# A change to a kernel

A Trainium2 kernel in raw Bass. Each change is traced through the code before it is run; then its result is given, and at the end why.

## The inputs

From the reference program:

~~~python
kernel_name = 'mk_cond_resid_d1_seqx_r4_b29770'
_drawn_inputs = setup_inputs
def setup_inputs(seed: int=0):
    np.random.seed(seed)
    _w = jnp.asarray
    def _rec_inputs():
        import jax
        import jax.numpy as jnp
        _rk = jax.random.key(seed)
        x = -0.000125 + 0.9999 * jax.random.normal(jax.random.fold_in(_rk, 1), (8, 256, 256), jnp.float32)
        _lenS = 256 - jax.random.randint(jax.random.fold_in(_rk, 7), (8,), 0, max(1, 256 // 4) + 1, jnp.int32)
        _lenS2 = 256 - jax.random.randint(jax.random.fold_in(_rk, 8), (8,), 0, max(1, 256 // 4) + 1, jnp.int32)
        cond_1024 = -0.00493535 + 1.00056 * jax.random.normal(jax.random.fold_in(_rk, 11), (8, 256), jnp.float32)
        return (x, cond_1024)
    x, cond_1024 = _rec_inputs()
    def _L0_cond_setup():
        import jax, jax.numpy as jnp
        import numpy as np
        def _lstm(x, h0, Wx, Wh, b):
            H = h0.shape[1]
            xW = jnp.einsum('ntd,dk->ntk', x, Wx) + b
            c0 = jnp.zeros_like(h0)
            def step(carry, xw_t):
                prev_h, prev_c = carry
                a = xw_t + prev_h @ Wh
                i = jax.nn.sigmoid(a[:, :H])
                f = jax.nn.sigmoid(a[:, H:2 * H])
                o = jax.nn.sigmoid(a[:, 2 * H:3 * H])
                g = jnp.tanh(a[:, 3 * H:])
                next_c = f * prev_c + i * g
                next_h = o * jnp.tanh(next_c)
                return ((next_h, next_c), next_h)
            _, hs = jax.lax.scan(step, (h0, c0), jnp.swapaxes(xW, 0, 1))
            return jnp.swapaxes(hs, 0, 1)
        key = jax.random.key(seed)
        k_x, k_h0, k_wx, k_wh = jax.random.split(key, 4)
        N, T, D, H = (64, 128, 256, 256)
        x = jax.random.normal(k_x, (N, T, D), dtype=jnp.float32)
        h0 = jax.random.normal(k_h0, (N, H), dtype=jnp.float32)
        Wx = jax.random.normal(k_wx, (D, 4 * H), dtype=jnp.float32) / jnp.sqrt(jnp.float32(D))
        Wh = jax.random.normal(k_wh, (H, 4 * H), dtype=jnp.float32) / jnp.sqrt(jnp.float32(H))
        b = jnp.zeros((4 * H,), dtype=jnp.float32)
        return {'x': x, 'h0': h0, 'Wx': Wx, 'Wh': Wh, 'b': b}
    _L0_cond_all = _L0_cond_setup()
    _L0_cond_in = {k: v for k, v in _L0_cond_all.items() if k in ('Wx', 'Wh', 'b')}
    del _L0_cond_all
    return {'x': x, 'cond_1024': cond_1024, 'L0_cond_Wx': _L0_cond_in['Wx'], 'L0_cond_Wh': _L0_cond_in['Wh'], 'L0_cond_b': _L0_cond_in['b']}
def setup_inputs(seed=0):
    import zlib
    import numpy as np
    out = dict(_drawn_inputs(seed))
    spreads = {'L0_cond_b': (0.0, 0.1)}
    factors = {'cond_1024': 4.727}
    for name, (base, spread) in spreads.items():
        noise = np.random.default_rng([zlib.crc32(name.encode()), seed]).standard_normal(out[name].shape)
        drawn = base * np.exp(spread * noise) if base else spread * noise
        out[name] = jnp.asarray(drawn.astype(out[name].dtype))
    for name, factor in factors.items():
        out[name] = (out[name] * factor).astype(out[name].dtype)
    return out
~~~

## The kernel

This version passes the check below.

~~~python
from contextlib import ExitStack
import concourse.bass as bass
from concourse import mybir
F32 = mybir.dt.float32
ALU = mybir.AluOpType
ACT = mybir.ActivationFunctionType
def lstm_residual_kernel(nc, x, cond, Wx, Wh, b, out):
    N, T, D = x.shape
    HID = cond.shape[1]
    P = 128
    U = 32
    NJ = P // U
    NC = HID // P
    NM = 4 * NC
    I, F, O, G = range(4)
    BLOCK = P // N
    NBLK = T // BLOCK
    BODY = 4
    KEPT = 4
    TURNS = BLOCK // KEPT
    W = KEPT * N
    LEAD = 2
    FIRST = BLOCK + LEAD
    BANKS = 6
    STEP = 2 * BANKS * N
    assert D == HID and NC == 2 and T % BLOCK == 0
    PLACE = {(F, 0): 0, (I, 0): 2, (G, 0): 3, (F, 1): 4, (I, 1): 6, (G, 1): 7, (O, 0): 8, (O, 1): 10}
    GAIN = {I: 1.0, F: 1.0, O: 1.0, G: 2.0}
    H_AT = NC * P
    H0_AT = NC * FIRST * N
    B_AT = H0_AT + NC * N
    x_steps = x.rearrange("n t d -> t n d")
    out_steps = out.rearrange("n t d -> t n d")
    with ExitStack() as ctx:
        def sb(name, shape, dt=F32):
            return ctx.enter_context(nc.sbuf_tensor(name, shape, dt))
        def pb(name):
            return ctx.enter_context(nc.psum_tensor(name, [P, 512], F32))
        def sem(name):
            return ctx.enter_context(nc.semaphore(name))
        wx = sb("wx", [P, NC, 4 * HID])
        wh = sb("wh", [P, NC, 4 * HID])
        wx_piece = [sb(f"wx_piece{s}", [P, P]) for s in range(KEPT)]
        b_in = sb("b_in", [NM, P])
        bias = sb("bias", [P, NM])
        ident = sb("ident", [P, P])
        cond_in = sb("cond_in", [N, HID])
        x_first = sb("x_first", [P, D])
        x_lead = sb("x_lead", [LEAD * N, D])
        x_rows = sb("x_rows", [P, D])
        xT_first = sb("xT_first", [P, NC, FIRST * N])
        xT = sb("xT", [P, NC, P])
        xproj_lead = sb("xproj_lead", [P, LEAD, STEP])
        xproj = [sb(f"xproj{i}", [P, BLOCK, STEP]) for i in range(2)]
        y = sb("y", [P, NBLK, D])
        y_last = sb("y_last", [W, D])
        h = sb("h", [P, NC, KEPT, N])
        hist = sb("hist", [P, NC, BLOCK, N])
        f_gate = sb("f_gate", [P, NC, N])
        o_gate = sb("o_gate", [P, NC, N])
        scan = sb("scan", [P, NC, 2, 3 * N])
        states = sb("states", [P, NC, 3 * N])
        tanh_c = sb("tanh_c", [P, NC, N])
        gates_ps = ctx.enter_context(nc.psum_tensor("gates_ps", [P, BANKS, 512], F32))
        proj_ps = pb("proj_ps")
        turn_ps = pb("turn_ps")
        def preact(t, bank, count):
            at = N * ((t - 1) % KEPT)
            return gates_ps[:, bank, 0:2 * W].rearrange("p (g w) -> p g w", w=W)[:, 0:count, at:at + N]
        def scan_by(c):
            return scan[:, c, 0, :].rearrange("p (n e) -> p e n", e=3)
        def scan_add(c):
            return scan[:, c, 1, :].rearrange("p (n e) -> p e n", e=3)
        def i_and_g(c):
            flat = scan[:, c, :, :].rearrange("p k e -> p (k e)")
            return flat[:, 2:2 + 2 * (3 * N - 2)].rearrange("p (g e) -> p g e", g=2)[:, :, 0:3 * N - 2:3]
        def c_of(c):
            return states[:, c, :].rearrange("p (n e) -> p e n", e=3)[:, 2, :]
        def projected(t):
            if t < LEAD:
                return xproj_lead[:, t, :]
            return xproj[(t - LEAD) // BLOCK % 2][:, (t - LEAD) % BLOCK, :]
        wx_loaded = [sem(f"wx_loaded{c}") for c in range(NC)]
        wh_loaded = sem("wh_loaded")
        b_loaded = sem("b_loaded")
        cond_loaded = sem("cond_loaded")
        x_first_loaded = sem("x_first_loaded")
        x_rows_loaded = sem("x_rows_loaded")
        y_loaded = sem("y_loaded")
        piece_loaded = [sem(f"piece_loaded{s}") for s in range(KEPT)]
        y_stored = sem("y_stored")
        ident_set = sem("ident_set")
        zeros_set = sem("zeros_set")
        bias_set = sem("bias_set")
        wh_scaled = sem("wh_scaled")
        x_turned = sem("x_turned")
        xT_ready = sem("xT_ready")
        piece_done = sem("piece_done")
        xproj_ready = sem("xproj_ready")
        early_seeded = sem("early_seeded")
        late_seeded = sem("late_seeded")
        f_done = [sem(f"f_done{c}") for c in range(NC)]
        ig_done = [sem(f"ig_done{c}") for c in range(NC)]
        o_done = [sem(f"o_done{c}") for c in range(NC)]
        f_ready = [sem(f"f_ready{c}") for c in range(NC)]
        scan_ready = [sem(f"scan_ready{c}") for c in range(NC)]
        c_ready = [sem(f"c_ready{c}") for c in range(NC)]
        factors_ready = [sem(f"factors_ready{c}") for c in range(NC)]
        h_ready = [sem(f"h_ready{c}") for c in range(NC)]
        hist_ready = sem("hist_ready")
        h_turned = sem("h_turned")
        y_ready = sem("y_ready")
        block = ctx.enter_context(nc.Block())
        @block.sync
        def _(sp):
            def load_window(w):
                w = min(w, NBLK - 1)
                t0 = BLOCK * w + LEAD
                t1 = min(t0 + BLOCK, T)
                sp.dma_start(x_rows[0:(t1 - t0) * N, :], x_steps[t0:t1]).then_inc(x_rows_loaded, 16)
            def load_piece(i):
                m, c = divmod(i % (NM * NC), NC)
                sp.dma_start(wx_piece[i % KEPT][:, :], Wx[P * c:P * (c + 1), P * m:P * (m + 1)]
                             ).then_inc(piece_loaded[i % KEPT], 16)
            sp.dma_start(x_first[:, :], x_steps[0:BLOCK]).then_inc(x_first_loaded, 16)
            sp.dma_start(x_lead[:, :], x_steps[BLOCK:FIRST]).then_inc(x_first_loaded, 16)
            sp.dma_start(cond_in[:, :], cond[:, :]).then_inc(cond_loaded, 16)
            sp.dma_start(b_in[:, :], b.rearrange("(m p) -> m p", p=P)).then_inc(b_loaded, 16)
            sp.dma_start(wh[:, 1, :], Wh[P:2 * P, :]).then_inc(wh_loaded, 16)
            load_window(1)
            for i in range(KEPT):
                load_piece(i)
            sp.wait_ge(zeros_set, 1)
            sp.dma_start(y[W:P, 0, :], x_steps[0:BLOCK - KEPT]).then_inc(y_loaded, 16)
            for k in range(1, NBLK):
                sp.dma_start(y[:, k, :], x_steps[BLOCK * k - KEPT:BLOCK * (k + 1) - KEPT]).then_inc(y_loaded, 16)
            sp.dma_start(y_last[:, :], x_steps[T - KEPT:T]).then_inc(y_loaded, 16)
            for k in range(NBLK):
                for s in range(BLOCK):
                    t = BLOCK * k + s
                    if t + KEPT < T:
                        sp.wait_ge(piece_done, NM + t + 1)
                        load_piece(t + KEPT)
                    if s == 1:
                        sp.wait_ge(x_turned, k + 2)
                        load_window(k + 2)
                    if s == 6 and k == 1:
                        sp.wait_ge(y_ready, 1)
                        sp.dma_start(out_steps[0:BLOCK - KEPT], y[W:P, 0, :]).then_inc(y_stored, 16)
                    if s == 6 and k > 1:
                        sp.wait_ge(y_ready, k)
                        sp.dma_start(out_steps[BLOCK * (k - 1) - KEPT:BLOCK * k - KEPT], y[:, k - 1, :]
                                     ).then_inc(y_stored, 16)
            sp.wait_ge(y_ready, NBLK)
            sp.dma_start(out_steps[T - BLOCK - KEPT:T - KEPT], y[:, NBLK - 1, :]).then_inc(y_stored, 16)
            sp.wait_ge(y_ready, NBLK + 1)
            sp.dma_start(out_steps[T - KEPT:T], y_last[:, :]).then_inc(y_stored, 16)
            sp.wait_ge(y_stored, 16 * (NBLK + 1))
        @block.gpsimd
        def _(pool):
            nc.gpsimd.memset(ident[:, :], 0.0).then_inc(ident_set, 1)
            pool.wait_ge(ident_set, 1)
            nc.gpsimd.affine_select(out=ident[:, :], in_=ident[:, :], compare_op=ALU.not_equal, fill=1.0,
                                    base=0, pattern=[[-1, P]], channel_multiplier=1).then_inc(ident_set, 1)
        @block.scalar
        def _(act):
            for c in range(NC):
                act.dma_start(wx[:, c, :], Wx[P * c:P * (c + 1), :]).then_inc(wx_loaded[c], 16)
            act.dma_start(wh[:, 0, :], Wh[0:P, :]).then_inc(wh_loaded, 16)
            def seed(t, banks, done):
                if t < LEAD:
                    act.wait_ge(xproj_ready, BLOCK)
                elif (t - LEAD) % BLOCK == 0:
                    act.wait_ge(xproj_ready, BLOCK * ((t - LEAD) // BLOCK + 1))
                at = N * ((t - 1) % KEPT)
                places = projected(t).rearrange("p (r g n) -> p r g n", g=2, n=N)
                nc.scalar.copy(gates_ps[:, banks, 0:2 * W].rearrange("p r (g w) -> p r g w", w=W)[:, :, :, at:at + N],
                               places[:, banks, :, :]).then_inc(done, 1)
            def keep_h(group):
                for c in range(NC):
                    act.wait_ge(h_ready[c], KEPT * (group + 1) + 1)
                if group % TURNS == TURNS - 1:
                    act.wait_ge(h_turned, group // TURNS + 1)
                at = KEPT * ((group + 1) % TURNS)
                nc.scalar.copy(hist[:, :, at:at + KEPT, :].rearrange("p c t n -> p c (t n)"),
                               h[:, :, :, :].rearrange("p c t n -> p c (t n)")).then_inc(hist_ready, KEPT)
            early, late = slice(0, 3), slice(3, BANKS)
            def forget(t, c):
                act.wait_ge(f_done[c], t + 1)
                nc.scalar.activation(f_gate[:, c:c + 1, :], preact(t, 2 * c, 1), ACT.Sigmoid).then_inc(f_ready[c], 1)
            def enter(t, c):
                act.wait_ge(ig_done[c], t + 1)
                nc.scalar.activation(i_and_g(c), preact(t, 2 * c + 1, 2), ACT.Sigmoid).then_inc(scan_ready[c], 1)
            def output(t, c):
                act.wait_ge(o_done[c], t + 1)
                return nc.scalar.activation(o_gate[:, c:c + 1, :], preact(t, 4 + c, 1), ACT.Sigmoid)
            def cell(t, c):
                act.wait_ge(c_ready[c], t + 1)
                return nc.scalar.activation(tanh_c[:, c, :], c_of(c), ACT.Tanh)
            seed(0, early, early_seeded)
            seed(0, late, late_seeded)
            for t in range(T):
                if t and t % KEPT == 0:
                    keep_h(t // KEPT - 1)
                forget(t, 0)
                enter(t, 0)
                forget(t, 1)
                if t + 1 < T:
                    seed(t + 1, early, early_seeded)
                enter(t, 1)
                cell(t, 0)
                output(t, 0).then_inc(factors_ready[0], 1)
                output(t, 1)
                cell(t, 1).then_inc(factors_ready[1], 1)
                if t + 1 < T:
                    seed(t + 1, late, late_seeded)
        @block.vector
        def _(dve):
            def copy_proj(count, m, to, steps, ps, start):
                q, c = divmod(m, NC)
                at = N * PLACE[q, c]
                dve.wait_ge(piece_done, count)
                return nc.vector.tensor_scalar(to[:, 0:steps, at:at + N],
                                               ps[:, start * N:(start + steps) * N].rearrange("p (t n) -> p t n", n=N),
                                               GAIN[q], bias[:, m:m + 1], ALU.mult, ALU.add)
            def copy_xT(count):
                dve.wait_ge(x_turned, count)
                nc.vector.tensor_copy(xT[:, :, :].rearrange("p c r -> p (c r)"), turn_ps[:, 0:NC * P]
                                      ).then_inc(xT_ready, BLOCK)
            def add_x(k):
                dve.wait_ge(h_turned, k + 1)
                nc.vector.tensor_tensor(y[:, k, :], turn_ps[:, H_AT:H_AT + NC * P], y[:, k, :], ALU.add).then_inc(y_ready, 1)
            def step(t):
                def keep(c):
                    dve.wait_ge(f_ready[c], t + 1)
                    nc.vector.tensor_tensor(scan_add(c)[:, 2, :], f_gate[:, c, :], c_of(c), ALU.mult).then_inc(scan_ready[c], 1)
                def new_c(c):
                    dve.wait_ge(scan_ready[c], 2 * (t + 1))
                    nc.vector.tensor_tensor_scan(states[:, c, :], scan[:, c, 0, :], scan[:, c, 1, :], 0.0, ALU.mult, ALU.add
                                                 ).then_inc(c_ready[c], 1)
                def hidden(c):
                    dve.wait_ge(factors_ready[c], t + 1)
                    nc.vector.tensor_tensor(h[:, c, t % KEPT, :], o_gate[:, c, :], tanh_c[:, c, :], ALU.mult
                                            ).then_inc(h_ready[c], 1)
                keep(0)
                new_c(0)
                keep(1)
                new_c(1)
                hidden(0)
                hidden(1)
            nc.vector.memset(y[0:W, 0, :], 0.0).then_inc(zeros_set, 1)
            nc.vector.memset(states[:, :, :], 0.0).then_inc(zeros_set, 1)
            for c in range(NC):
                nc.vector.memset(scan_by(c)[:, 0, :], 0.0).then_inc(zeros_set, 1)
                nc.vector.memset(scan_by(c)[:, 1, :], 2.0).then_inc(zeros_set, 1)
                nc.vector.memset(scan_add(c)[:, 1, :], -1.0).then_inc(zeros_set, 1)
            nc.vector.memset(h[:, :, 0:KEPT - 1, :], 0.0).then_inc(zeros_set, 1)
            nc.vector.memset(hist[:, :, 0:KEPT, :], 0.0).then_inc(zeros_set, 1)
            for tile in (xproj_lead, *xproj):
                nc.vector.memset(tile[:, :, :], 0.0).then_inc(zeros_set, 1)
            dve.wait_ge(x_turned, 1)
            nc.vector.tensor_copy(xT_first[:, :, :].rearrange("p c r -> p (c r)"), turn_ps[:, 0:H0_AT]
                                  ).then_inc(xT_ready, BLOCK)
            nc.vector.tensor_scalar(bias[:, 0:NC * G], turn_ps[:, B_AT:B_AT + NC * G], GAIN[I], None, ALU.mult
                                    ).then_inc(bias_set, 1)
            nc.vector.tensor_scalar(bias[:, NC * G:NM], turn_ps[:, B_AT + NC * G:B_AT + NM], GAIN[G], None, ALU.mult
                                    ).then_inc(bias_set, 1)
            for c in range(NC):
                nc.vector.tensor_scalar(h[:, c, KEPT - 1, :], turn_ps[:, H0_AT + N * c:H0_AT + N * (c + 1)], 1.0, None,
                                        ALU.mult).then_inc(h_ready[c], 1)
            dve.wait_ge(bias_set, 2)
            dve.wait_ge(zeros_set, 13)
            first_ps = [proj_ps, *(gates_ps[:, i, :] for i in range(BANKS)), turn_ps]
            for m in range(NM):
                copy_proj(m + 1, m, xproj_lead, LEAD, first_ps[m], 0)
                copy_proj(m + 1, m, xproj[0], BLOCK, first_ps[m], LEAD).then_inc(xproj_ready, NC)
            dve.wait_ge(wh_loaded, 16 * NC)
            nc.vector.tensor_scalar(wh[:, :, G * HID:4 * HID], wh[:, :, G * HID:4 * HID], 2.0, None, ALU.mult
                                    ).then_inc(wh_scaled, 1)
            copy_xT(2)
            for k in range(NBLK):
                for s in range(BLOCK):
                    step(BLOCK * k + s)
                    if s % NC == NC - 1:
                        m = s // NC
                        copy_proj(NM + BLOCK * k + s + 1, m, xproj[(k + 1) % 2], BLOCK, proj_ps, 0).then_inc(xproj_ready, NC)
                    if s == BLOCK - 1:
                        copy_xT(k + 3)
                    if s == 2 and k >= 1:
                        if k == 1:
                            dve.wait_ge(y_loaded, 16 * (NBLK + 1))
                        add_x(k - 1)
            add_x(NBLK - 1)
            dve.wait_ge(h_turned, NBLK + 1)
            nc.vector.tensor_tensor(y_last[:, :], proj_ps[0:W, 0:NC * P], y_last[:, :], ALU.add).then_inc(y_ready, 1)
        @block.tensor
        def _(pe):
            def turn_x():
                for c in range(NC):
                    last = nc.tensor.transpose(turn_ps[:, P * c:P * (c + 1)], x_rows[:, P * c:P * (c + 1)], ident[:, :])
                last.then_inc(x_turned, 1)
            def turn_h():
                for c in range(NC):
                    last = nc.tensor.transpose(turn_ps[:, H_AT + P * c:H_AT + P * (c + 1)],
                                               hist[:, c, :, :].rearrange("p t n -> p (t n)"), ident[:, :])
                last.then_inc(h_turned, 1)
            def recur(c, q, to, z0=0, z1=KEPT, cols=U):
                bank, at = PLACE[q, to] // 2, W * (PLACE[q, to] % 2) + N * z0
                for j in range(P // cols):
                    col = HID * q + P * to + cols * j
                    last = nc.tensor.matmul(gates_ps[cols * j:cols * (j + 1), bank, at:at + N * (z1 - z0)],
                                            wh[:, c, col:col + cols], h[:, c, z0:z1, :].rearrange("p t n -> p (t n)"),
                                            start=False, stop=(c == NC - 1), skip_group_check=True)
                return last
            def step(t0, t, s):
                z = s % KEPT
                one = ((z - 1) % KEPT, (z - 1) % KEPT + 1)
                pe.wait_ge(h_ready[0], t + (s + 1))
                pe.wait_ge(early_seeded, t + (s + 1))
                for q in (F, I, G):
                    recur(0, q, 0)
                recur(0, F, 1)
                pe.wait_ge(h_ready[1], t + (s + 1))
                recur(1, F, 0, *one).then_inc(f_done[0], 1)
                recur(1, I, 0, *one)
                recur(1, G, 0, *one).then_inc(ig_done[0], 1)
                recur(1, F, 1).then_inc(f_done[1], 1)
                pe.wait_ge(late_seeded, t + (s + 1))
                for q in (I, G):
                    recur(0, q, 1)
                recur(1, I, 1, *one)
                recur(1, G, 1, *one).then_inc(ig_done[1], 1)
                for c in range(NC):
                    last = recur(c, O, 0)
                last.then_inc(o_done[0], 1)
                recur(0, O, 1, *((1, KEPT) if z == 0 else (0, z)))
                recur(1, O, 1).then_inc(o_done[1], 1)
                c = s % NC
                if c == 0:
                    pe.wait_ge(xproj_ready, t + (BLOCK + s))
                if s == 0:
                    pe.wait_ge(xT_ready, t0 + 2 * BLOCK)
                pe.wait_ge(piece_loaded[z], 4 * t + 16 * (s // KEPT + 1))
                last = nc.tensor.matmul(proj_ps[:, 0:P], wx_piece[z][:, :], xT[:, c, :], start=(c == 0), stop=(c == NC - 1),
                                        skip_group_check=True)
                last.then_inc(piece_done, 1)
            def warm_up(count):
                for _ in range(count):
                    nc.tensor.matmul(gates_ps[:, BANKS - 1, 0:P], ident[:, :], ident[:, :], start=True, stop=True)
            pe.wait_ge(ident_set, 2)
            warm_up(12)
            pe.wait_ge(x_first_loaded, 32)
            for c in range(NC):
                at = FIRST * N * c
                nc.tensor.transpose(turn_ps[:, at:at + P], x_first[:, P * c:P * (c + 1)], ident[:, :])
                nc.tensor.transpose(turn_ps[:, at + P:at + FIRST * N], x_lead[:, P * c:P * (c + 1)],
                                    ident[0:LEAD * N, 0:LEAD * N])
            pe.wait_ge(cond_loaded, 16)
            for c in range(NC):
                nc.tensor.transpose(turn_ps[:, H0_AT + N * c:H0_AT + N * (c + 1)], cond_in[:, P * c:P * (c + 1)],
                                    ident[0:N, 0:N])
            pe.wait_ge(b_loaded, 16)
            nc.tensor.transpose(turn_ps[:, B_AT:B_AT + NM], b_in[:, :], ident[0:NM, 0:NM]).then_inc(x_turned, 1)
            warm_up(4)
            pe.wait_ge(xT_ready, 1)
            pe.wait_ge(bias_set, 2)
            for c in range(NC):
                pe.wait_ge(h_ready[c], 1)
            first_ps = [proj_ps, *(gates_ps[:, i, :] for i in range(BANKS)), turn_ps]
            for c in range(NC):
                pe.wait_ge(wx_loaded[c], 16)
                for m in range(NM):
                    last = nc.tensor.matmul(first_ps[m][:, 0:FIRST * N], wx[:, c, P * m:P * (m + 1)], xT_first[:, c, :],
                                            start=(c == 0), stop=(c == NC - 1), skip_group_check=True)
                    if c == NC - 1:
                        last.then_inc(piece_done, 1)
            pe.wait_ge(xproj_ready, BLOCK)
            pe.wait_ge(x_rows_loaded, 16)
            turn_x()
            pe.wait_ge(wh_scaled, 1)
            with pe.Fori(0, T, BLOCK) as t0:
                with pe.Fori(t0, t0 + BLOCK, BODY) as t:
                    for s in range(BODY):
                        step(t0, t, s)
                pe.wait_ge(hist_ready, t0 + (BLOCK - KEPT))
                turn_h()
                pe.wait_ge(x_rows_loaded, t0 + 2 * BLOCK)
                turn_x()
            for c in range(NC):
                pe.wait_ge(h_ready[c], T + 1)
            pe.wait_ge(xproj_ready, BLOCK * (NBLK + 1))
            for c in range(NC):
                last = nc.tensor.transpose(proj_ps[0:W, P * c:P * (c + 1)], h[:, c, :, :].rearrange("p t n -> p (t n)"),
                                           ident[:, :])
            last.then_inc(h_turned, 1)
_INS = ['x', 'cond_1024', 'L0_cond_Wx', 'L0_cond_Wh', 'L0_cond_b']
_OUTS = [((8, 256, 256), 'float32')]
def kernel(**inputs):
    import numpy as _np
    import concourse.bacc as _bacc
    from concourse import mybir as _mybir
    from concourse.bass_utils import run_bass_kernel_spmd as _run
    nc = _bacc.Bacc("TRN2", target_bir_lowering=False, num_devices=1)
    arrays, args = {}, []
    for name in _INS:
        a = _np.ascontiguousarray(inputs[name])
        arrays[f"in_{name}_dram"] = a
        args.append(nc.dram_tensor(f"in_{name}_dram", a.shape, _mybir.dt.from_np(a.dtype), kind="ExternalInput").ap())
    for i, (shape, dtype) in enumerate(_OUTS):
        dt = _mybir.dt.from_np(_np.dtype(dtype))
        args.append(nc.dram_tensor(f"out_{i}_dram", shape, dt, kind="ExternalOutput").ap())
    lstm_residual_kernel(nc, *args)
    r = _run(nc, [arrays], core_ids=[0])
    got = tuple(r.results[0][f"out_{i}_dram"] for i in range(len(_OUTS)))
    return got[0]
~~~

## The check

Each version is built for the chip and then run in the instruction-level simulator with its race detector on. The run must end, and the outputs must be finite and agree with the reference within bounds. A version can fail by a data race, a semaphore race, a deadlock, NaN or inf, wrong values, a read of memory that it has not written, or a refusal by the build. The simulator fills memory that was never written with NaN and refuses most reads of bytes that still belong to an earlier tile.

## Change 1, to the kernel above

~~~diff
--- before.py
+++ after.py
@@ -16,9 +16,10 @@
     BLOCK = P // N
     NBLK = T // BLOCK
     BODY = 4
-    KEPT = 4
-    TURNS = BLOCK // KEPT
-    W = KEPT * N
+    NBODY = T // BODY
+    QUAD = BODY * N
+    PER = BLOCK // BODY
+    W = QUAD
     LEAD = 2
     FIRST = BLOCK + LEAD
     BANKS = 6
@@ -40,7 +41,7 @@
             return ctx.enter_context(nc.semaphore(name))
         wx = sb("wx", [P, NC, 4 * HID])
         wh = sb("wh", [P, NC, 4 * HID])
-        wx_piece = [sb(f"wx_piece{s}", [P, P]) for s in range(KEPT)]
+        wx_piece = [sb(f"wx_piece{s}", [P, P]) for s in range(BODY)]
         b_in = sb("b_in", [NM, P])
         bias = sb("bias", [P, NM])
         ident = sb("ident", [P, P])
@@ -49,13 +50,14 @@
         x_lead = sb("x_lead", [LEAD * N, D])
         x_rows = sb("x_rows", [P, D])
         xT_first = sb("xT_first", [P, NC, FIRST * N])
+        x_quad = sb("x_quad", [QUAD, D])
         xT = sb("xT", [P, NC, P])
+        xT_next = sb("xT_next", [P, NC, P])
+        signal = sb("signal", [1, T])
         xproj_lead = sb("xproj_lead", [P, LEAD, STEP])
         xproj = [sb(f"xproj{i}", [P, BLOCK, STEP]) for i in range(2)]
-        y = sb("y", [P, NBLK, D])
-        y_last = sb("y_last", [W, D])
-        h = sb("h", [P, NC, KEPT, N])
-        hist = sb("hist", [P, NC, BLOCK, N])
+        y = sb("y", [QUAD, NBODY, D])
+        h = sb("h", [P, NC, BODY, N])
         f_gate = sb("f_gate", [P, NC, N])
         o_gate = sb("o_gate", [P, NC, N])
         scan = sb("scan", [P, NC, 2, 3 * N])
@@ -65,7 +67,7 @@
         proj_ps = pb("proj_ps")
         turn_ps = pb("turn_ps")
         def preact(t, bank, count):
-            at = N * ((t - 1) % KEPT)
+            at = N * ((t - 1) % BODY)
             return gates_ps[:, bank, 0:2 * W].rearrange("p (g w) -> p g w", w=W)[:, 0:count, at:at + N]
         def scan_by(c):
             return scan[:, c, 0, :].rearrange("p (n e) -> p e n", e=3)
@@ -86,19 +88,21 @@
         cond_loaded = sem("cond_loaded")
         x_first_loaded = sem("x_first_loaded")
         x_rows_loaded = sem("x_rows_loaded")
-        y_loaded = sem("y_loaded")
-        piece_loaded = [sem(f"piece_loaded{s}") for s in range(KEPT)]
+        x_quad_loaded = sem("x_quad_loaded")
+        y_loaded = [sem(f"y_loaded{i}") for i in range(4)]
+        piece_loaded = [sem(f"piece_loaded{s}") for s in range(BODY)]
         y_stored = sem("y_stored")
         ident_set = sem("ident_set")
         zeros_set = sem("zeros_set")
         bias_set = sem("bias_set")
         wh_scaled = sem("wh_scaled")
         x_turned = sem("x_turned")
-        xT_ready = sem("xT_ready")
+        xT_first_set = sem("xT_first_set")
+        x_copied = sem("x_copied")
+        piece_go = sem("piece_go")
         piece_done = sem("piece_done")
         xproj_ready = sem("xproj_ready")
-        early_seeded = sem("early_seeded")
-        late_seeded = sem("late_seeded")
+        seeded = sem("seeded")
         f_done = [sem(f"f_done{c}") for c in range(NC)]
         ig_done = [sem(f"ig_done{c}") for c in range(NC)]
         o_done = [sem(f"o_done{c}") for c in range(NC)]
@@ -107,83 +111,91 @@
         c_ready = [sem(f"c_ready{c}") for c in range(NC)]
         factors_ready = [sem(f"factors_ready{c}") for c in range(NC)]
         h_ready = [sem(f"h_ready{c}") for c in range(NC)]
-        hist_ready = sem("hist_ready")
         h_turned = sem("h_turned")
         y_ready = sem("y_ready")
         block = ctx.enter_context(nc.Block())
         @block.sync
         def _(sp):
-            def load_window(w):
-                w = min(w, NBLK - 1)
-                t0 = BLOCK * w + LEAD
-                t1 = min(t0 + BLOCK, T)
-                sp.dma_start(x_rows[0:(t1 - t0) * N, :], x_steps[t0:t1]).then_inc(x_rows_loaded, 16)
+            def load_quad(g):
+                t0 = FIRST + BLOCK + BODY * g
+                t0, t1 = (t0, min(t0 + BODY, T)) if t0 < T else (T - BODY, T)
+                sp.dma_start(x_quad[0:(t1 - t0) * N, :], x_steps[t0:t1]).then_inc(x_quad_loaded, 16)
+            def load_y(w):
+                sp.dma_start(y[:, w, :], x_steps[BODY * w:BODY * (w + 1)]).then_inc(y_loaded[w % 4], 16)
+            def store_y(w):
+                sp.wait_ge(y_ready, w + 1)
+                sp.dma_start(out_steps[BODY * w:BODY * (w + 1)], y[:, w, :]).then_inc(y_stored, 16)
             def load_piece(i):
                 m, c = divmod(i % (NM * NC), NC)
-                sp.dma_start(wx_piece[i % KEPT][:, :], Wx[P * c:P * (c + 1), P * m:P * (m + 1)]
-                             ).then_inc(piece_loaded[i % KEPT], 16)
+                sp.dma_start(wx_piece[i % BODY][:, :], Wx[P * c:P * (c + 1), P * m:P * (m + 1)]
+                             ).then_inc(piece_loaded[i % BODY], 16)
             sp.dma_start(x_first[:, :], x_steps[0:BLOCK]).then_inc(x_first_loaded, 16)
             sp.dma_start(x_lead[:, :], x_steps[BLOCK:FIRST]).then_inc(x_first_loaded, 16)
             sp.dma_start(cond_in[:, :], cond[:, :]).then_inc(cond_loaded, 16)
             sp.dma_start(b_in[:, :], b.rearrange("(m p) -> m p", p=P)).then_inc(b_loaded, 16)
             sp.dma_start(wh[:, 1, :], Wh[P:2 * P, :]).then_inc(wh_loaded, 16)
-            load_window(1)
-            for i in range(KEPT):
+            sp.dma_start(x_rows[:, :], x_steps[FIRST:FIRST + BLOCK]).then_inc(x_rows_loaded, 16)
+            for i in range(BODY):
                 load_piece(i)
-            sp.wait_ge(zeros_set, 1)
-            sp.dma_start(y[W:P, 0, :], x_steps[0:BLOCK - KEPT]).then_inc(y_loaded, 16)
-            for k in range(1, NBLK):
-                sp.dma_start(y[:, k, :], x_steps[BLOCK * k - KEPT:BLOCK * (k + 1) - KEPT]).then_inc(y_loaded, 16)
-            sp.dma_start(y_last[:, :], x_steps[T - KEPT:T]).then_inc(y_loaded, 16)
-            for k in range(NBLK):
-                for s in range(BLOCK):
-                    t = BLOCK * k + s
-                    if t + KEPT < T:
+            load_quad(0)
+            load_y(0)
+            load_y(1)
+            for w in range(NBODY):
+                for s in range(BODY):
+                    t = BODY * w + s
+                    if t + BODY < T:
                         sp.wait_ge(piece_done, NM + t + 1)
-                        load_piece(t + KEPT)
-                    if s == 1:
-                        sp.wait_ge(x_turned, k + 2)
-                        load_window(k + 2)
-                    if s == 6 and k == 1:
-                        sp.wait_ge(y_ready, 1)
-                        sp.dma_start(out_steps[0:BLOCK - KEPT], y[W:P, 0, :]).then_inc(y_stored, 16)
-                    if s == 6 and k > 1:
-                        sp.wait_ge(y_ready, k)
-                        sp.dma_start(out_steps[BLOCK * (k - 1) - KEPT:BLOCK * k - KEPT], y[:, k - 1, :]
-                                     ).then_inc(y_stored, 16)
-            sp.wait_ge(y_ready, NBLK)
-            sp.dma_start(out_steps[T - BLOCK - KEPT:T - KEPT], y[:, NBLK - 1, :]).then_inc(y_stored, 16)
-            sp.wait_ge(y_ready, NBLK + 1)
-            sp.dma_start(out_steps[T - KEPT:T], y_last[:, :]).then_inc(y_stored, 16)
-            sp.wait_ge(y_stored, 16 * (NBLK + 1))
+                        load_piece(t + BODY)
+                    if s == 0 and w + 2 < NBODY:
+                        load_y(w + 2)
+                    if s == 2 and w > 0:
+                        store_y(w - 1)
+                    if s == 2 and w + 1 < NBODY:
+                        sp.wait_ge(x_turned, w + 3)
+                        load_quad(w + 1)
+            store_y(NBODY - 1)
+            sp.wait_ge(y_stored, 16 * NBODY)
         @block.gpsimd
         def _(pool):
             nc.gpsimd.memset(ident[:, :], 0.0).then_inc(ident_set, 1)
             pool.wait_ge(ident_set, 1)
             nc.gpsimd.affine_select(out=ident[:, :], in_=ident[:, :], compare_op=ALU.not_equal, fill=1.0,
                                     base=0, pattern=[[-1, P]], channel_multiplier=1).then_inc(ident_set, 1)
+            for w in range(NBODY):
+                for s in range(BODY):
+                    t = BODY * w + s
+                    if s == 2:
+                        pool.wait_ge(x_quad_loaded, 16 * (w + 1))
+                        if w > 0:
+                            pool.wait_ge(y_ready, w)
+                    if t % NC == 0:
+                        pool.wait_ge(xproj_ready, BLOCK + t)
+                    pool.wait_ge(piece_loaded[s], 16 * (w + 1))
+                    if t % BLOCK == 0:
+                        pool.wait_ge(x_copied, t + 1)
+                    if t % BLOCK == 0 and t > 0:
+                        pool.wait_ge(piece_done, NM + t)
+                        nc.gpsimd.tensor_copy(xT[:, :, :], xT_next[:, :, :]).then_inc(piece_go, 1)
+                    else:
+                        nc.gpsimd.memset(signal[:, t:t + 1], 0.0).then_inc(piece_go, 1)
         @block.scalar
         def _(act):
             for c in range(NC):
                 act.dma_start(wx[:, c, :], Wx[P * c:P * (c + 1), :]).then_inc(wx_loaded[c], 16)
             act.dma_start(wh[:, 0, :], Wh[0:P, :]).then_inc(wh_loaded, 16)
-            def seed(t, banks, done):
+            def seed(t, banks):
                 if t < LEAD:
                     act.wait_ge(xproj_ready, BLOCK)
                 elif (t - LEAD) % BLOCK == 0:
                     act.wait_ge(xproj_ready, BLOCK * ((t - LEAD) // BLOCK + 1))
-                at = N * ((t - 1) % KEPT)
+                at = N * ((t - 1) % BODY)
                 places = projected(t).rearrange("p (r g n) -> p r g n", g=2, n=N)
-                nc.scalar.copy(gates_ps[:, banks, 0:2 * W].rearrange("p r (g w) -> p r g w", w=W)[:, :, :, at:at + N],
-                               places[:, banks, :, :]).then_inc(done, 1)
-            def keep_h(group):
-                for c in range(NC):
-                    act.wait_ge(h_ready[c], KEPT * (group + 1) + 1)
-                if group % TURNS == TURNS - 1:
-                    act.wait_ge(h_turned, group // TURNS + 1)
-                at = KEPT * ((group + 1) % TURNS)
-                nc.scalar.copy(hist[:, :, at:at + KEPT, :].rearrange("p c t n -> p c (t n)"),
-                               h[:, :, :, :].rearrange("p c t n -> p c (t n)")).then_inc(hist_ready, KEPT)
+                return nc.scalar.copy(gates_ps[:, banks, 0:2 * W].rearrange("p r (g w) -> p r g w", w=W)[:, :, :, at:at + N],
+                                      places[:, banks, :, :])
+            def copy_quad(w):
+                act.wait_ge(x_turned, w + 3)
+                nc.scalar.copy(xT_next[:, :, QUAD * (w % PER):QUAD * (w % PER + 1)],
+                               turn_ps[:, 0:NC * QUAD].rearrange("p (c r) -> p c r", c=NC)).then_inc(x_copied, BODY)
             early, late = slice(0, 3), slice(3, BANKS)
             def forget(t, c):
                 act.wait_ge(f_done[c], t + 1)
@@ -197,23 +209,23 @@
             def cell(t, c):
                 act.wait_ge(c_ready[c], t + 1)
                 return nc.scalar.activation(tanh_c[:, c, :], c_of(c), ACT.Tanh)
-            seed(0, early, early_seeded)
-            seed(0, late, late_seeded)
+            seed(0, early)
+            seed(0, late).then_inc(seeded, 1)
             for t in range(T):
-                if t and t % KEPT == 0:
-                    keep_h(t // KEPT - 1)
+                if t % BODY == BODY - 1:
+                    copy_quad(t // BODY)
                 forget(t, 0)
                 enter(t, 0)
                 forget(t, 1)
                 if t + 1 < T:
-                    seed(t + 1, early, early_seeded)
+                    seed(t + 1, early)
                 enter(t, 1)
                 cell(t, 0)
                 output(t, 0).then_inc(factors_ready[0], 1)
                 output(t, 1)
                 cell(t, 1).then_inc(factors_ready[1], 1)
                 if t + 1 < T:
-                    seed(t + 1, late, late_seeded)
+                    seed(t + 1, late).then_inc(seeded, 1)
         @block.vector
         def _(dve):
             def copy_proj(count, m, to, steps, ps, start):
@@ -223,13 +235,10 @@
                 return nc.vector.tensor_scalar(to[:, 0:steps, at:at + N],
                                                ps[:, start * N:(start + steps) * N].rearrange("p (t n) -> p t n", n=N),
                                                GAIN[q], bias[:, m:m + 1], ALU.mult, ALU.add)
-            def copy_xT(count):
-                dve.wait_ge(x_turned, count)
-                nc.vector.tensor_copy(xT[:, :, :].rearrange("p c r -> p (c r)"), turn_ps[:, 0:NC * P]
-                                      ).then_inc(xT_ready, BLOCK)
-            def add_x(k):
-                dve.wait_ge(h_turned, k + 1)
-                nc.vector.tensor_tensor(y[:, k, :], turn_ps[:, H_AT:H_AT + NC * P], y[:, k, :], ALU.add).then_inc(y_ready, 1)
+            def add_x(w):
+                dve.wait_ge(y_loaded[w % 4], 16 * (w // 4 + 1))
+                dve.wait_ge(h_turned, w + 2)
+                nc.vector.tensor_tensor(y[:, w, :], turn_ps[0:QUAD, H_AT:H_AT + D], y[:, w, :], ALU.add).then_inc(y_ready, 1)
             def step(t):
                 def keep(c):
                     dve.wait_ge(f_ready[c], t + 1)
@@ -240,7 +249,7 @@
                                                  ).then_inc(c_ready[c], 1)
                 def hidden(c):
                     dve.wait_ge(factors_ready[c], t + 1)
-                    nc.vector.tensor_tensor(h[:, c, t % KEPT, :], o_gate[:, c, :], tanh_c[:, c, :], ALU.mult
+                    nc.vector.tensor_tensor(h[:, c, t % BODY, :], o_gate[:, c, :], tanh_c[:, c, :], ALU.mult
                                             ).then_inc(h_ready[c], 1)
                 keep(0)
                 new_c(0)
@@ -248,28 +257,26 @@
                 new_c(1)
                 hidden(0)
                 hidden(1)
-            nc.vector.memset(y[0:W, 0, :], 0.0).then_inc(zeros_set, 1)
             nc.vector.memset(states[:, :, :], 0.0).then_inc(zeros_set, 1)
             for c in range(NC):
                 nc.vector.memset(scan_by(c)[:, 0, :], 0.0).then_inc(zeros_set, 1)
                 nc.vector.memset(scan_by(c)[:, 1, :], 2.0).then_inc(zeros_set, 1)
                 nc.vector.memset(scan_add(c)[:, 1, :], -1.0).then_inc(zeros_set, 1)
-            nc.vector.memset(h[:, :, 0:KEPT - 1, :], 0.0).then_inc(zeros_set, 1)
-            nc.vector.memset(hist[:, :, 0:KEPT, :], 0.0).then_inc(zeros_set, 1)
+            nc.vector.memset(h[:, :, 0:BODY - 1, :], 0.0).then_inc(zeros_set, 1)
             for tile in (xproj_lead, *xproj):
                 nc.vector.memset(tile[:, :, :], 0.0).then_inc(zeros_set, 1)
             dve.wait_ge(x_turned, 1)
             nc.vector.tensor_copy(xT_first[:, :, :].rearrange("p c r -> p (c r)"), turn_ps[:, 0:H0_AT]
-                                  ).then_inc(xT_ready, BLOCK)
+                                  ).then_inc(xT_first_set, 1)
             nc.vector.tensor_scalar(bias[:, 0:NC * G], turn_ps[:, B_AT:B_AT + NC * G], GAIN[I], None, ALU.mult
                                     ).then_inc(bias_set, 1)
             nc.vector.tensor_scalar(bias[:, NC * G:NM], turn_ps[:, B_AT + NC * G:B_AT + NM], GAIN[G], None, ALU.mult
                                     ).then_inc(bias_set, 1)
             for c in range(NC):
-                nc.vector.tensor_scalar(h[:, c, KEPT - 1, :], turn_ps[:, H0_AT + N * c:H0_AT + N * (c + 1)], 1.0, None,
+                nc.vector.tensor_scalar(h[:, c, BODY - 1, :], turn_ps[:, H0_AT + N * c:H0_AT + N * (c + 1)], 1.0, None,
                                         ALU.mult).then_inc(h_ready[c], 1)
             dve.wait_ge(bias_set, 2)
-            dve.wait_ge(zeros_set, 13)
+            dve.wait_ge(zeros_set, 11)
             first_ps = [proj_ps, *(gates_ps[:, i, :] for i in range(BANKS)), turn_ps]
             for m in range(NM):
                 copy_proj(m + 1, m, xproj_lead, LEAD, first_ps[m], 0)
@@ -277,34 +284,32 @@
             dve.wait_ge(wh_loaded, 16 * NC)
             nc.vector.tensor_scalar(wh[:, :, G * HID:4 * HID], wh[:, :, G * HID:4 * HID], 2.0, None, ALU.mult
                                     ).then_inc(wh_scaled, 1)
-            copy_xT(2)
+            dve.wait_ge(x_turned, 2)
+            nc.vector.tensor_copy(xT[:, :, :].rearrange("p c r -> p (c r)"), turn_ps[:, 0:NC * P]).then_inc(x_copied, 1)
             for k in range(NBLK):
                 for s in range(BLOCK):
                     step(BLOCK * k + s)
                     if s % NC == NC - 1:
                         m = s // NC
                         copy_proj(NM + BLOCK * k + s + 1, m, xproj[(k + 1) % 2], BLOCK, proj_ps, 0).then_inc(xproj_ready, NC)
-                    if s == BLOCK - 1:
-                        copy_xT(k + 3)
-                    if s == 2 and k >= 1:
-                        if k == 1:
-                            dve.wait_ge(y_loaded, 16 * (NBLK + 1))
-                        add_x(k - 1)
-            add_x(NBLK - 1)
-            dve.wait_ge(h_turned, NBLK + 1)
-            nc.vector.tensor_tensor(y_last[:, :], proj_ps[0:W, 0:NC * P], y_last[:, :], ALU.add).then_inc(y_ready, 1)
+                    if s % BODY == 0 and (k or s):
+                        add_x(PER * k + s // BODY - 1)
+            add_x(NBODY - 1)
         @block.tensor
         def _(pe):
             def turn_x():
                 for c in range(NC):
                     last = nc.tensor.transpose(turn_ps[:, P * c:P * (c + 1)], x_rows[:, P * c:P * (c + 1)], ident[:, :])
                 last.then_inc(x_turned, 1)
-            def turn_h():
+            def turn_quad():
                 for c in range(NC):
-                    last = nc.tensor.transpose(turn_ps[:, H_AT + P * c:H_AT + P * (c + 1)],
-                                               hist[:, c, :, :].rearrange("p t n -> p (t n)"), ident[:, :])
-                last.then_inc(h_turned, 1)
-            def recur(c, q, to, z0=0, z1=KEPT, cols=U):
+                    last = nc.tensor.transpose(turn_ps[:, QUAD * c:QUAD * (c + 1)], x_quad[:, P * c:P * (c + 1)],
+                                               ident[0:QUAD, 0:QUAD])
+                last.then_inc(x_turned, 1)
+            def turn_h(c):
+                return nc.tensor.transpose(turn_ps[0:QUAD, H_AT + P * c:H_AT + P * (c + 1)],
+                                           h[:, c, :, :].rearrange("p t n -> p (t n)"), ident[:, :])
+            def recur(c, q, to, z0=0, z1=BODY, cols=U):
                 bank, at = PLACE[q, to] // 2, W * (PLACE[q, to] % 2) + N * z0
                 for j in range(P // cols):
                     col = HID * q + P * to + cols * j
@@ -312,11 +317,10 @@
                                             wh[:, c, col:col + cols], h[:, c, z0:z1, :].rearrange("p t n -> p (t n)"),
                                             start=False, stop=(c == NC - 1), skip_group_check=True)
                 return last
-            def step(t0, t, s):
-                z = s % KEPT
-                one = ((z - 1) % KEPT, (z - 1) % KEPT + 1)
+            def step(t, s):
+                z = (s - 1) % BODY
+                one = (z, z + 1)
                 pe.wait_ge(h_ready[0], t + (s + 1))
-                pe.wait_ge(early_seeded, t + (s + 1))
                 for q in (F, I, G):
                     recur(0, q, 0)
                 recur(0, F, 1)
@@ -325,25 +329,27 @@
                 recur(1, I, 0, *one)
                 recur(1, G, 0, *one).then_inc(ig_done[0], 1)
                 recur(1, F, 1).then_inc(f_done[1], 1)
-                pe.wait_ge(late_seeded, t + (s + 1))
+                pe.wait_ge(seeded, t + (s + 1))
                 for q in (I, G):
                     recur(0, q, 1)
                 recur(1, I, 1, *one)
                 recur(1, G, 1, *one).then_inc(ig_done[1], 1)
+                if s == 0:
+                    turn_h(0)
                 for c in range(NC):
                     last = recur(c, O, 0)
                 last.then_inc(o_done[0], 1)
-                recur(0, O, 1, *((1, KEPT) if z == 0 else (0, z)))
+                if s == 0:
+                    turn_h(1).then_inc(h_turned, 1)
+                recur(0, O, 1, *((1, BODY) if s == 0 else (0, s)))
                 recur(1, O, 1).then_inc(o_done[1], 1)
                 c = s % NC
-                if c == 0:
-                    pe.wait_ge(xproj_ready, t + (BLOCK + s))
-                if s == 0:
-                    pe.wait_ge(xT_ready, t0 + 2 * BLOCK)
-                pe.wait_ge(piece_loaded[z], 4 * t + 16 * (s // KEPT + 1))
-                last = nc.tensor.matmul(proj_ps[:, 0:P], wx_piece[z][:, :], xT[:, c, :], start=(c == 0), stop=(c == NC - 1),
+                pe.wait_ge(piece_go, t + (s + 1))
+                last = nc.tensor.matmul(proj_ps[:, 0:P], wx_piece[s][:, :], xT[:, c, :], start=(c == 0), stop=(c == NC - 1),
                                         skip_group_check=True)
                 last.then_inc(piece_done, 1)
+                if s == 2:
+                    turn_quad()
             def warm_up(count):
                 for _ in range(count):
                     nc.tensor.matmul(gates_ps[:, BANKS - 1, 0:P], ident[:, :], ident[:, :], start=True, stop=True)
@@ -362,7 +368,7 @@
             pe.wait_ge(b_loaded, 16)
             nc.tensor.transpose(turn_ps[:, B_AT:B_AT + NM], b_in[:, :], ident[0:NM, 0:NM]).then_inc(x_turned, 1)
             warm_up(4)
-            pe.wait_ge(xT_ready, 1)
+            pe.wait_ge(xT_first_set, 1)
             pe.wait_ge(bias_set, 2)
             for c in range(NC):
                 pe.wait_ge(h_ready[c], 1)
@@ -378,21 +384,15 @@
             pe.wait_ge(x_rows_loaded, 16)
             turn_x()
             pe.wait_ge(wh_scaled, 1)
-            with pe.Fori(0, T, BLOCK) as t0:
-                with pe.Fori(t0, t0 + BLOCK, BODY) as t:
-                    for s in range(BODY):
-                        step(t0, t, s)
-                pe.wait_ge(hist_ready, t0 + (BLOCK - KEPT))
-                turn_h()
-                pe.wait_ge(x_rows_loaded, t0 + 2 * BLOCK)
-                turn_x()
+            pe.wait_ge(seeded, 1)
+            with pe.Fori(0, T, BODY) as t:
+                for s in range(BODY):
+                    step(t, s)
             for c in range(NC):
                 pe.wait_ge(h_ready[c], T + 1)
-            pe.wait_ge(xproj_ready, BLOCK * (NBLK + 1))
-            for c in range(NC):
-                last = nc.tensor.transpose(proj_ps[0:W, P * c:P * (c + 1)], h[:, c, :, :].rearrange("p t n -> p (t n)"),
-                                           ident[:, :])
-            last.then_inc(h_turned, 1)
+            pe.wait_ge(x_copied, T + 1)
+            turn_h(0)
+            turn_h(1).then_inc(h_turned, 1)
 _INS = ['x', 'cond_1024', 'L0_cond_Wx', 'L0_cond_Wh', 'L0_cond_b']
 _OUTS = [((8, 256, 256), 'float32')]
 def kernel(**inputs):
~~~

### Trace

1. The diff, in order.
- Constants: KEPT becomes BODY=4. NBODY=64, QUAD=32, PER=4, W=32.
- Buffers: adds `x_quad`, `xT_next` and `signal`, makes `y` [32,64,256], and removes `hist` and `y_last`.
- Semaphores: adds `x_quad_loaded`, `y_loaded[4]`, `xT_first_set`, `x_copied`, `piece_go` and `seeded`. Removes `xT_ready`, `early_seeded`, `late_seeded` and `hist_ready`.
- SP: loads x and y, and stores y, by groups of four steps.
- Pool: gathers waits and signals `piece_go`; copies `xT_next` to `xT` every 16 steps.
- ACT: `seed` increments only for the late half; `copy_quad` replaces `keep_h`.
- DVE: `add_x` runs per group of four; a single prologue copy fills `xT`; `zeros_set` is awaited at 11.
- PE: `turn_h(c)` is inside step s=0 and `turn_quad` at the end of s=2. The nested loops become one.

2. Space and counts. `y` takes 64*256*4 = 64 KiB per partition. The rest is near 40 KiB, far below 208 KiB. `zeros_set`: states 1, scan 6, h 1, xproj tiles 3, giving 11, which matches.

3. Does losing `early_seeded` let PE accumulate in banks 0 to 2 before the seed? Step t starts with `h_ready[0]` >= t+1. That comes from `hidden(0)` of t-1, which needs `factors_ready[0]` >= t, incremented by `output(t-1,0)`. ACT issues `seed(t, early)` before that output, and its queue is strict FIFO. Step 0 has `pe.wait_ge(seeded, 1)` ahead of the loop, on the late seed that follows the early one. Banks 3 to 5 have `seeded` >= t+s+1. The order holds.

4. Slots of h. In s=0, `turn_h(0)` reads h[:,0,0:4]. `hidden(0)` of the same step writes slot 0 only after `output(t,0)`, which awaits `o_done[0]`, incremented after `turn_h(0)` on PE. `turn_h(1)` likewise precedes `o_done[1]`, on which `hidden(1)` depends. The range for `recur(0, O, 1)` is (1,4) at s=0 and (0,s) otherwise, so it contains slot s-1 and excludes slot s. At t=0 slots 0..2 are zeros and slot 3 holds h0, ordered by `h_ready` >= 1.

5. y values. Body 0 raises `h_turned` to 1 with the initial h. Body 1 raises it to 2 with steps 0..3, and `add_x(0)` waits for 2. The last, `add_x(63)`, waits for 65: 64 bodies plus the epilogue. `y_loaded[w % 4]` holds one load in flight: `load_y(w+4)` follows a piece in body w+2, and Pool awaited `y_ready` >= w+1 in body w+1 at s=2. Values and counts agree.

6. x values. `load_quad(g)` starts at step 34+4g. The next xT window, for block 2 of projection, starts at 34. `copy_quad(0..3)` fills four 32-column parts; `x_copied` is 1+16=17 when Pool at t=16 waits for 17. A middle trip, t=128, waits for 129 = 1+4*32. At g=55 only 16 rows are loaded and the rest are old finite rows, for steps past T. Pool's overwrite of `xT` waits `piece_done` >= NM+t, so all earlier PE reads have ended. The later `copy_quad(4)` needs `turn_quad` after `piece_go`, hence after Pool's copy.

7. Can Pool's `x_copied` >= 1 be met by ACT instead of DVE? ACT's first increment needs `x_turned` 3, from `turn_quad` after `piece_go` 3, which lies after Pool's wait. No mixing arises.

8. Deadlock? At w=0, `turn_quad` needs piece_go 3; Pool needs `xproj_ready` 18, from `copy_proj` after step 1, which needs `piece_done` 10. ACT's `copy_quad(0)` at t=3 then sees `x_turned` 3. SP at s=2 stores y(w-1) once `add_x(w-1)`, which follows step 4w, is done. Each wait looks backward, so the chain moves.

9. Operand rules. Pool touches only SBUF. `turn_quad` takes [32,128] with a 32x32 identity; `turn_h` writes [32,128] with the full identity. `signal` is only written. All are legal shapes.

10. Bank `turn_ps`, steady state. `turn_quad` in body w follows `h_ready[0]` of step 4w+1, so `add_x(w-1)` on DVE, placed after step 4w, has ended. `turn_h` of body w+1 follows the outputs of step 4w+3, which ACT issues after `copy_quad(w)`. The epilogue has `h_ready` T+1 and `x_copied` 257. Those pairs are ordered.

11. Bank `turn_ps`, first trip. DVE's prologue ends with the wh scaling `.then_inc(wh_scaled, 1)`, then `dve.wait_ge(x_turned, 2)` and the copy of `turn_ps[:, 0:NC * P]` into `xT`, which increments `x_copied`. PE does `turn_x()`, waits `wh_scaled` 1 and `seeded` 1, and enters step 0. Is DVE's copy ordered before `turn_h(0)` there? The waits in step 0 up to it are `h_ready[0]` >= 1, `h_ready[1]` >= 1 and `seeded` >= 1. The `h_ready` increments and `wh_scaled` precede the copy on DVE; `seeded` depends only on `xproj_ready` 16, also earlier. The one wait that carries `x_copied` is `piece_go` >= 1 at the end of the step, after both `turn_h(0)` and `turn_h(1)`. Before the change `turn_h` stood at the end of a block, behind the `xT_ready` wait.

12. What the pair touches. `turn_h(0)` writes partitions 0..31, columns 256..383; `turn_h(1)` columns 384..511. DVE reads all partitions, columns 0..255. The bytes are disjoint, but this is one 2 KiB bank and quadrant 0 is shared. The Trainium skill's PSUM page says a TensorE write and a VectorE read of one bank and quadrant collide even at disjoint columns, and must be guarded by bank. In time, the DVE copy of 256 columns probably ends before the dozens of matmuls ahead of `turn_h(0)`, but no semaphore makes it so.

13. Forecast. Values, counts and progress hold. The single hole is the prologue `xT` copy against `turn_h` in step 0 on bank `turn_ps`, unordered on every schedule though perhaps not overlapping in time. A detector that works by ordering and by bank reports it; one that looks at bytes or actual overlap would let it pass. The expected failure is the unordered PSUM bank access.

Verdict before the run: it fails with a data race (chance of passing: 40 in 100).

### Result

The version failed with a data race.

~~~text
PsumBankConflict: PSUM bank conflict (core 0): PE WRITE(turn_ps) and the earlier DVE READ(turn_ps) both use PSUM bank 7, partitions 0-31, and nothing orders them: the earlier instruction is DVE instruction #34 and engine PE is only synchronized with DVE instructions through #33.
Prior Instruction I-6524 : DVE TensorCopy wait:S[x_turned]>=2 out=[dt.float32@xT_set:[[256, 128], [1, 256]]] in=[dt.float32@turn_ps_set:[[512, 128], [1, 256]]]  update:S[x_copied]++1
Current Instruction I-10160 :  PE Matmult out=[dt.float32@turn_ps_set+256:[[512, 32], [1, 128]]] in=[dt.float32@ident_set:[[128, 128], [1, 128]], dt.float32@h_set:[[64, 128], [1, 32]]] start_tensor_calc=True stop_tensor_calc=True is_transpose=True tile_size=(128, 32) tile_position=(0, 0) 
~~~

## Trying a fix

Step 11 already found this: DVE instruction #34 is the prologue `TensorCopy` that increments `x_copied`, and the `Matmult` at `turn_ps` offset 256 is `turn_h(0)` of the first trip. PE is synchronized with DVE only through #33. PE has to wait for `x_copied` 1 before the loop.

~~~diff
--- before.py
+++ after.py
@@ -385,4 +385,5 @@
             turn_x()
             pe.wait_ge(wh_scaled, 1)
+            pe.wait_ge(x_copied, 1)
             pe.wait_ge(seeded, 1)
             with pe.Fori(0, T, BODY) as t:
~~~

The wait puts the prologue read of `turn_ps` before both `turn_h` transposes of the first trip. It cannot deadlock: the copy needs `x_turned` 2, which `turn_x()` raises earlier on PE. ACT's first increment of `x_copied` needs `turn_quad` inside the loop, so it comes after the wait, and the final count T+1 is unchanged. The wait needs no space. A fault hidden in a later trip remains possible, but the other pairs on this bank trace as ordered. Chance of passing: 88 in 100.

The patched version passed the check.

The run confirms that with `pe.wait_ge(x_copied, 1)` the version passes; it was not run on a chip. The patch cures the fault and keeps all of change 1. It gives up any overlap of the `xT` copy with step 0's matmuls ahead of `turn_h(0)`. "PE has to wait for `x_copied` 1 before the loop" is too strict: the same wait right before `turn_h(0)` would also order the pair.

## Why change 1 failed

The deciding rule, from the Trainium skill's PSUM page, goes by bank and 32-partition quadrant, so disjoint columns do not help. The old kernel put `turn_h()` after a block whose step `s == 0` waited on `xT_ready`.

On a chip an overlap would raise `PSUM_COLLISION` and could corrupt the read. Forty-eight matmuls precede `turn_h(0)`, so the copy probably finishes first; whether they overlap was not run.

The trace in hindsight. Step 11 decided it, by listing PE's waits in step 0 and finding `x_copied` carried only by `piece_go`. Step 12 supplied the bank and quadrant rule. Recounted: `zeros_set` 11, `h_turned` 65 for `add_x(63)`, `x_copied` 17 at t=16 and 129 at t=128, 16 rows at g=55, and `xproj_ready` 18 at t=2 all hold. Step 13 left open whether the detector works by ordering and bank or by bytes; the message settles it for ordering and bank. The patched version passed, which fits the findings of steps 3 to 10 under this check.

To carry over. When a PSUM access is moved earlier, list the waits ahead of it on every trip, the first included, against each access to that bank and quadrant by another engine, the prologue's among them. Compare by bank and quadrant, not by columns.
